# A change to a kernel

A Trainium2 kernel in raw Bass. Each change is traced through the code before it is run; then its result is given, and at the end why.

## The inputs

From the reference program:

~~~python
kernel_name = 'mk_xattn_ffn_d4_seqx_r8_5d6018'
~~~

The reference program's inputs, by name, type and shape:

~~~text
x: float32 [2, 512, 128]
ctx_768: float32 [2, 77, 96]
mask_BxS_bf1: bool [2, 512]
mask_BxS2_bf1: bool [2, 77]
mask_BxS2_bk0: bool [2, 77]
L0_xattn_Wq: float32 [128, 128]
L0_xattn_Wk: float32 [96, 128]
L0_xattn_Wv: float32 [96, 128]
L0_xattn_W_film_in: float32 [128, 256]
L0_xattn_b_film_in: float32 [256]
L0_xattn_W_film_out: float32 [128, 256]
L0_xattn_b_film_out: float32 [256]
L0_xattn_g_norm_in: float32 [128]
L0_xattn_b_norm_in: float32 [128]
L0_xattn_g_norm_out: float32 [128]
L0_xattn_b_norm_out: float32 [128]
L0_xattn_g_ffn: float32 [128]
L0_xattn_b_ffn: float32 [128]
L0_xattn_W1: float32 [128, 512]
L0_xattn_b1: float32 [512]
L0_xattn_W2: float32 [512, 128]
L0_xattn_b2: float32 [128]
L0_xattn_log_dt: float32 [128]
L0_xattn_A_re: float32 [128, 64]
L0_xattn_A_im: float32 [128, 64]
L0_xattn_C_re: float32 [128, 64]
L0_xattn_C_im: float32 [128, 64]
L0_xattn_D_skip: float32 [128]
L0_xattn_mod_gate: float32 []
L0_ffn_Wq: float32 [128, 1024]
L0_ffn_bq: float32 [1024]
L0_ffn_Wk: float32 [128, 1024]
L0_ffn_bk: float32 [1024]
L0_ffn_Wv: float32 [128, 1024]
L0_ffn_bv: float32 [1024]
L0_ffn_Wr: float32 [128, 16]
L0_ffn_br: float32 [16]
L0_ffn_Wo: float32 [256, 128]
L0_ffn_bo: float32 [128]
L1_xattn_Wq: float32 [128, 128]
L1_xattn_Wk: float32 [128, 96]
L1_xattn_Wv: float32 [128, 96]
L1_xattn_Wo: float32 [128, 128]
L1_ffn_signatures_raw: float32 [64, 128]
L1_ffn_knot_values: float32 [8]
L1_ffn_temperature: float32 [1]
L1_ffn_compress_w1: float32 [128, 32]
L1_ffn_compress_b1: float32 [32]
L1_ffn_compress_w2: float32 [32, 2]
L1_ffn_compress_b2: float32 [2]
L1_ffn_spline_w1: float32 [64, 2, 16]
L1_ffn_spline_b1: float32 [64, 16]
L1_ffn_spline_w2: float32 [64, 16, 1]
L1_ffn_spline_b2: float32 [64, 1]
L1_ffn_directions: float32 [64, 128]
L1_ffn_norm_gamma: float32 [128]
L1_ffn_norm_beta: float32 [128]
L1_ffn_output_scale: float32 [1]
L2_xattn_ln_x_g: float32 [96]
L2_xattn_ln_x_b: float32 [96]
L2_xattn_ln_l_g: float32 [128]
L2_xattn_ln_l_b: float32 [128]
L2_xattn_qn_g: float32 [64]
L2_xattn_kn_g: float32 [64]
L2_xattn_Wq: float32 [128, 128]
L2_xattn_Wkv: float32 [256, 96]
L2_xattn_Wlkv: float32 [256, 128]
L2_xattn_Wo: float32 [128, 128]
L2_xattn_bo: float32 [128]
L2_ffn_router_w: float32 [8, 128]
L2_ffn_expert_bias: float32 [8]
L2_ffn_w1: float32 [8, 256, 128]
L2_ffn_w3: float32 [8, 256, 128]
L2_ffn_w2: float32 [8, 128, 256]
L2_ffn_sw1: float32 [2, 256, 128]
L2_ffn_sw3: float32 [2, 256, 128]
L2_ffn_sw2: float32 [2, 128, 256]
L3_xattn_Wq: float32 [128, 1024]
L3_xattn_Wk: float32 [96, 1024]
L3_xattn_Wv: float32 [96, 1024]
L3_xattn_Wo: float32 [1024, 128]
L3_xattn_bo: float32 [128]
L3_ffn_W_fc: float32 [512, 128]
L3_ffn_ln_w: float32 [512]
L3_ffn_ln_b: float32 [512]
L3_ffn_W_proj: float32 [128, 512]
~~~

## The kernel

This version passes the check below. Parts that the changes do not touch are left out, as marked.

~~~python
import numpy as np
import concourse.bass as bass
from concourse import mybir
from contextlib import ExitStack
F32 = mybir.dt.float32
U32 = mybir.dt.uint32
I32 = mybir.dt.int32
U8 = mybir.dt.uint8
ALU = mybir.AluOpType
ACT = mybir.ActivationFunctionType
AX = mybir.AxisListType
P = 128
NB, S, D = 2, 512, 128
NT = NB * S // P
TB = S // P
NC, DC = 77, 96
TOK = NB * S
# ... lines 18 to 24 left out
NE, NSH, HE = 8, 2, 256
H3, D3 = 16, 64
# ... lines 27 to 57 left out
def program(nc, A, out):
    ctx = ExitStack()
    with ctx:
# ... lines 61 to 64 left out
        bank = [ctx.enter_context(nc.psum_tensor(f"bank{i}", [P, 512], F32)) for i in range(8)]
        arenaA, arenaB = sb("arenaA", P, 12288), sb("arenaB", P, 14592)
        def part(region, at, *shape):
            n = int(np.prod(shape))
            v = region[:, at:at + n]
            if len(shape) == 1:
                return v
            names = "abcd"[:len(shape)]
            return v.rearrange(f"p ({' '.join(names)}) -> p {' '.join(names)}", **dict(zip(names, shape)))
# ... lines 74 to 91 left out
        X = sb("X", P, NT, D)
        xn = sb("xn", P, NT, D)
        xnT = sb("xnT", P, TOK)
# ... lines 95 to 108 left out
        ln_moments, ln_rstd, ln_done = sem("ln_moments"), sem("ln_rstd"), sem("ln_done")
        ln_turned, ln_T = sem("ln_turned"), sem("ln_T")
# ... lines 111 to 129 left out
            def link(self, ins):
                self.n += 1
                ins.then_inc(self.s, 1)
                self.eng.wait_ge(self.s, self.n)
        def bc(col, *shape):
            while len(col.shape) < len(shape):
                col = col.unsqueeze(len(col.shape))
            return col.broadcast_to(list(shape))
# ... lines 138 to 145 left out
        def vec_moments(st, src, which=range(NB)):
            for b in which:
                for t in range(b * TB, (b + 1) * TB):
                    ins = nc.vector.bn_stats(stats[:, t, :], src[:, t, :])
                st.link(ins)
                vec_aggregate(b)
# ... lines 152 to 161 left out
        def vec_normalise(dve, i, src, dst, which=range(NB)):
            for b in which:
                dve.wait_ge(ln_rstd, NB * i + b + 1)
                for t in range(b * TB, (b + 1) * TB):
                    nc.vector.tensor_scalar(dst[:, t, :], src[:, t, :], mv[:, t, 0:1], rstd[:, t:t + 1],
                                            ALU.subtract, ALU.mult).then_inc(ln_done, 1)
        def vec_normalise_add(dve, i, src, g, which):
            for b in which:
# ... lines 170 to 172 left out
                for t in r:
                    nc.vector.scalar_tensor_tensor(tmp[:, t, :], src[:, t, :], mv[:, t, 0:1], g, ALU.subtract, ALU.mult).then_inc(ln_done, 1)
                for t in r:
                    dve.wait_ge(ln_done, NT * LN_ADDED[i - 1] + t + 1)
# ... lines 177 to 181 left out
        def pool_add_row(pool, row, after):
            pool.wait_ge(ln_done, after)
            nc.gpsimd.tensor_tensor(X[:], X[:], bm(row, NT), ALU.add).then_inc(row_added, 1)
        def pe_turn(pe, done, before, src, which=range(NB), banks=(0, 1)):
            for t in range(which[0] * TB, (which[-1] + 1) * TB):
                pe.wait_ge(done, before + t + 1)
                ins = nc.tensor.transpose(bank[banks[t // TB]][:, (t % TB) * P:(t % TB + 1) * P], src[:, t, :], ident)
                if t % TB == TB - 1:
                    ins.then_inc(ln_turned, 1)
# ... lines 191 to 193 left out
        def act_turned(act, n, scale=None, bias=None, which=range(NB), banks=(0, 1)):
            for b in which:
                act.wait_ge(ln_turned, NB * n + b + 1)
                dst = xnT[:, b * S:(b + 1) * S]
                if scale is None:
                    ins = nc.scalar.copy(dst, bank[banks[b]][:])
                elif bias is None:
                    ins = nc.scalar.activation(dst, bank[banks[b]][:], ACT.Copy, scale=scale)
                else:
                    ins = nc.scalar.activation(dst, bank[banks[b]][:], ACT.Identity, scale=scale, bias=bias)
                ins.then_inc(ln_T, 1)
# ... lines 205 to 226 left out
        xt = sb("xt", P, NT, D)
# ... lines 228 to 299 left out
        def pe_scores0(pe):
            for t in range(NT):
                if t == 0:
                    pe.wait_ge(ctx0_copy, 2 + H0)
                if t % TB == 0:
                    pe.wait_ge(ln_T, t // TB + 1)
# ... lines 306 to 343 left out
        def vec_weight0(dve, st, g):
# ... lines 345 to 347 left out
            nc.vector.tensor_tensor(w0[:, r], w0[:, r], bc(tmask[:, r], P, 2, H0), ALU.mult).then_inc(w_ready, 1)
# ... lines 349 to 354 left out
        def act_sums0(act, g):
            act.wait_ge(top_ready, g + 1)
            act.wait_ge(e0_ready, 2 * g + 2)
            for t in GROUPS[g]:
                for h in range(H0):
                    ins = nc.scalar.activation(s0[:, t, h, 0:KEEP], top0[:, t, h, :], ACT.Exp, scale=SC0, bias=nb0[:, t, h:h + 1],
                                               accum_out=sum0[:, t, h:h + 1])
# ... lines 362 to 533 left out
        def act_s4_columns(act):
# ... lines 535 to 537 left out
            A_(hh4[:, :, 0:LA // 2], vH[:, :, LA // 2:0:-1], ACT.Sin, scale=V["lowturn"], bias=V["qturn"]).then_inc(s4_act, 1)
# ... lines 539 to 543 left out
        def act_s4_turns(act):
            A_ = nc.scalar.activation
            act.wait_ge(s4_vec, V_GC)
            A_(gg4[:], gg4[:], ACT.Sin, scale=-TURN, bias=V["qturn"]).then_inc(s4_act, 1)
            act.wait_ge(s4_vec, V_GS)
            A_(sG, sG, ACT.Sin, scale=-TURN, bias=V["oturn"]).then_inc(s4_act, 1)
# ... lines 550 to 587 left out
        def pe_dft_x(pe, b, chunks):
            pe.wait_ge(*loaded["dft"])
            for q4 in chunks:
                pe.wait_ge(xk_ready, b * TB + q4 + 1)
# ... lines 592 to 655 left out
        def pool_skip(pool, st, b):
# ... lines 657 to 662 left out
            tt(tmp[:, r], tmp[:, r], xn[:, r], ALU.add).then_inc(skip_ready, 1)
# ... lines 664 to 676 left out
        def pe_ffn0_up(pe, b):
# ... lines 678 to 681 left out
            pe.wait_ge(ln_T, NB * 1 + b + 1)
# ... lines 683 to 696 left out
        def act_ffn0(act):
            n = 0
            for b in range(NB):
                act_turned(act, 1, V["g_ffn"], V["b_ffn"], [b])
                for c in range(4):
                    act.wait_ge(ff_mm, n + 1)
                    nc.scalar.activation(hT0[:, c, b * S:(b + 1) * S], bank[4 + n % 4][:], ACT.Gelu,
                                         bias=V["b1"][:, c:c + 1]).then_inc(ff_gelu, 1)
# ... lines 705 to 749 left out
        def pe_route(pe):
            for b in range(NB):
                pe.wait_ge(ln_T, NB * 2 + b + 1)
                nc.tensor.matmul(bank[2 + b][0:HF, :], wr, xnT[:, b * S:(b + 1) * S], start=True, stop=True).then_inc(route_pe, 1)
# ... lines 754 to 793 left out
        def act_route(act):
            act.wait_ge(route_vec, 2)
            nc.scalar.activation(dt2[:], dt2[:], ACT.Exp, accum_out=gsum[:]).then_inc(rt_exp, 1)
# ... lines 797 to 807 left out
        def pe_qk0(pe, b):
            pe.wait_ge(heads_ready, b + 1)
            pe.wait_ge(heads_act, b + 1)
            for pair in range(2):
                for w in range(2):
# ... lines 813 to 817 left out
                    nc.tensor.matmul(bank[2 + n % 4][:], wsel[:, b, w, 2 * pair:2 * pair + 2, :].rearrange("p j c -> p (j c)"),
                                     xnT[:, b * S:(b + 1) * S], start=True, stop=True).then_inc(qk_mm, 1)
# ... lines 820 to 828 left out
        def act_qk0(act):
            n = 0
            for b in range(NB):
                for pair in range(2):
                    for w, (dst, sc) in enumerate(((qT, DF ** -0.5), (kT, 1.0))):
                        act.wait_ge(qk_mm, n + 1)
                        nc.scalar.activation(dst[:, b, pair, :], bank[2 + n % 4][:], ACT.Identity, scale=sc,
                                             bias=bsel[:, b, pair, w:w + 1]).then_inc(qk_ready, 1)
# ... lines 837 to 905 left out
        def vec_attend0(dve, st):
            Vv = nc.vector
            for n in range(NU + 4):
                if n < NU:
                    t, pair = n // 2, n % 2
                    for i in range(2):
                        h = 2 * pair + i
                        dve.wait_ge(sc_mm, 2 * n + i + 1)
                        Vv.tensor_reduce(nmax0[:, t, h:h + 1], bank[2 * (n % 2) + i][:], AX.X, ALU.max, negate=True).then_inc(sc_max, 1)
                m = n - 1
                if 0 <= m < NU:
                    t, hs = m // 2, slice(2 * (m % 2), 2 * (m % 2) + 2)
                    dve.wait_ge(sc_exp, 2 * (m + 1))
                    Vv.reciprocal(rinv0[:, t, hs], rsum0[:, t, hs]).then_inc(rinv_ready, 1)
# ... lines 920 to 949 left out
        def act_attend0(act):
            for n in range(NU + 2):
# ... lines 952 to 957 left out
                if n < NU:
# ... lines 959 to 961 left out
                    for i in range(2):
                        h = 2 * pair + i
                        act.wait_ge(sc_max, 2 * n + i + 1)
                        nc.scalar.activation(pb0[:, n % 2, i, :], bank[2 * (n % 2) + i][:], ACT.Exp, bias=nmax0[:, t, h:h + 1],
                                             accum_out=rsum0[:, t, h:h + 1]).then_inc(sc_exp, 1)
# ... lines 967 to 972 left out
        def pool_bias(pool, i, row, ready):
            pool.wait_ge(ln_done, NT * (i + 1))
# ... lines 975 to 1007 left out
        def pe_l1x(pe):
            for b in range(NB):
                pe_turn(pe, ln_done, NT * 4, xn, [b])
                pe_spin(6, 2)
                pe.wait_ge(ln_T, NB * 3 + b + 1)
# ... lines 1013 to 1041 left out
        def act_l1x(act):
# ... lines 1043 to 1048 left out
            for t in range(NT):
                nc.scalar.activation(e1[:, t, :], s1[:, t, :], ACT.Exp, scale=r1[:, t // TB:t // TB + 1], bias=mx1[:, t:t + 1],
                                     accum_out=rs1[:, t:t + 1]).then_inc(e1_ready, 1)
# ... lines 1052 to 1058 left out
        def vec_l1x(dve, st):
# ... lines 1060 to 1076 left out
            Vv.tensor_tensor(mx1[:].rearrange("p (b q) -> p b q", b=NB), mx1[:].rearrange("p (b q) -> p b q", b=NB),
                             bc(r1[:], P, NB, TB), ALU.mult).then_inc(l1x_vec, 1)
            for b, r in enumerate(halves()):
# ... lines 1080 to 1086 left out
                vec_moments(st, X, [b])
# ... lines 1088 to 1107 left out
        def vec_sigs(dve, st):
# ... lines 1109 to 1115 left out
            st.link(Vv.tensor_reduce(sig[:, 0:NCL], sg.rearrange("p (c j) -> p c j", c=NCL), AX.X, ALU.add))
# ... lines 1117 to 1120 left out
            Vv.reciprocal(rden[:], rden[:]).then_inc(sig_ready, 1)
        def pe_l1f(pe):
            pe.wait_ge(sig_ready, 1)
            for b in range(NB):
                pe.wait_ge(ln_T, NB * 4 + b + 1)
                for q4 in range(TB):
                    t = b * TB + q4
                    ins = nc.tensor.matmul(bank[2 + b][:, q4 * NG:(q4 + 1) * NG], xnT[:, t * P:(t + 1) * P], sig[:], start=True, stop=True)
                ins.then_inc(l1f_pe, 1)
            for b in range(NB):
                nc.tensor.matmul(bank[4 + b][0:CMP, :], V["cw1"], xnT[:, b * S:(b + 1) * S], start=True, stop=True).then_inc(l1f_pe, 1)
# ... lines 1132 to 1141 left out
            for b in range(NB):
                pe.wait_ge(l1f_vec, 4 + b)
                for q4 in range(TB):
                    ins = nc.tensor.transpose(bank[b][0:NTL, q4 * P:(q4 + 1) * P], oh1[:, b * TB + q4, :], ident)
# ... lines 1146 to 1156 left out
        def act_l1f(act):
            act.wait_ge(l1f_vec, 1)
            nc.scalar.activation(sg, sc1[:, :, 0:NCL], ACT.Exp, scale=-1.0).then_inc(l1f_act, 1)
            for b in range(NB):
                act.wait_ge(l1f_pe, b + 3)
                nc.scalar.activation(hT1[:, b * S:(b + 1) * S], bank[4 + b][0:CMP, :], ACT.Gelu, bias=V["cb1"][0:CMP]).then_inc(l1f_act, 1)
# ... lines 1163 to 1165 left out
            nc.scalar.activation(sg, cand, ACT.Exp, scale=-1.0).then_inc(l1f_act, 1)
# ... lines 1167 to 1176 left out
        def vec_gates(st):
# ... lines 1178 to 1181 left out
            L(Vv.reciprocal(fr, sg))
            L(Vv.tensor_scalar(fr, fr, float(KN - 1), None, ALU.mult))
            L(Vv.tensor_tensor(pick[:, :, :, 1:], fr.unsqueeze(3).broadcast_to([P, NT, TPC, KN - 2]), row(V["iota8"][:, 1:KN - 1]), ALU.is_ge))
            L(Vv.tensor_reduce(lo, pick[:, :, :, 1:], AX.X, ALU.add))
# ... lines 1186 to 1188 left out
            L(Vv.tensor_reduce(vl, held, AX.X, ALU.add))
            L(Vv.tensor_tensor(held, pick, row(kd[:]), ALU.mult))
            L(Vv.tensor_reduce(dv, held, AX.X, ALU.add))
            L(Vv.tensor_tensor(dv, fr, dv, ALU.mult))
            L(Vv.tensor_tensor(ga, vl, dv, ALU.add))
        def first_best(st, vals, best, onehot):
            Vv = nc.vector
            rev = bm(V["rev8"], NT)
            st.link(Vv.tensor_reduce(best[:], vals[:], AX.X, ALU.max))
            st.link(Vv.tensor_tensor(onehot[:], vals[:], bc(best[:], P, NT, 8), ALU.is_equal))
            st.link(Vv.tensor_tensor(onehot[:], onehot[:], rev, ALU.mult))
            st.link(Vv.tensor_reduce(best[:], onehot[:], AX.X, ALU.max))
            st.link(Vv.tensor_tensor(onehot[:], onehot[:], bc(best[:], P, NT, 8), ALU.is_equal))
        def vec_l1f(dve, st):
# ... lines 1203 to 1213 left out
            for t in range(NT):
                ins = Vv.tensor_tensor(oh1[:, t].rearrange("p (c j) -> p c j", c=NCL), sc1[:, t, NCL:NG].rearrange("p (c j) -> p c j", c=NCL),
                                       bc(ocl[:, t], P, NCL, TPC), ALU.mult)
            st.link(ins)
            Vv.tensor_reduce(cand, oh1[:].rearrange("p t (c j) -> p t j c", c=NCL), AX.X, ALU.add).then_inc(l1f_vec, 1)
# ... lines 1219 to 1221 left out
            for r in halves():
                for t in range(r.start, r.stop):
                    ins = Vv.tensor_tensor(oh1[:, t].rearrange("p (c j) -> p c j", c=NCL), bm(osl[:, t], NCL), bc(ocl[:, t], P, NCL, TPC), ALU.mult)
# ... lines 1225 to 1227 left out
            for b, r in enumerate(halves()):
                dve.wait_ge(l1f_act, 9 + 2 * b)
                h, x, g = hh1[:, r], hx1[:, r], got[:, r]
                Vv.tensor_tensor(h, g[:, :, 0:G_], bc(comp[:, r, 0], P, TB, G_), ALU.mult)
                st.link(Vv.tensor_tensor(x, g[:, :, G_:2 * G_], bc(comp[:, r, 1], P, TB, G_), ALU.mult))
# ... lines 1233 to 1235 left out
                st.link(Vv.tensor_reduce(mag[:, r], h, AX.X, ALU.add))
                st.link(Vv.tensor_tensor(mag[:, r], mag[:, r], g[:, :, 4 * G_], ALU.add))
                st.link(Vv.tensor_scalar(mag[:, r], mag[:, r], V["oscale"], None, ALU.mult))
                for t in range(r.start, r.stop):
                    ins = Vv.scalar_tensor_tensor(xt[:, t, :], got[:, t, 4 * G_ + 1:TABW], mag[:, t:t + 1], xn[:, t, :], ALU.mult, ALU.add)
                st.link(ins)
                vec_moments(st, xt, [b])
# ... lines 1243 to 1268 left out
        sc2 = [part(v[:].rearrange("p t d -> p (t d)"), 0, TB * H2, NC) for v in (xt, xn)]
# ... lines 1270 to 1315 left out
        def vec_c2_squares(dve, st):
            dve.wait_ge(c2_copy, 2)
            st.link(nc.vector.tensor_tensor(sqc[:], kvc[:, :, 0:D], kvc[:, :, 0:D], ALU.mult))
            nc.vector.tensor_reduce(ssc[:].rearrange("p b h -> p (b h)"), sqc[:].rearrange("p b (h c) -> p (b h) c", h=H2), AX.X, ALU.add).then_inc(c2_stats, 1)
# ... lines 1320 to 1324 left out
        def vec_c2_scale(dve):
            dve.wait_ge(c2_powers, 2)
            for b in range(NB):
                kk = kvc[:, b, 0:D].rearrange("p (h c) -> p h c", h=H2)
                ins = nc.vector.tensor_tensor(kk, kk, bc(ssc[:, b], NC, H2, D2), ALU.mult)
# ... lines 1330 to 1338 left out
        def vec_latents(dve):
            dve.wait_ge(twice_ready, 2)
            for t in range(NT):
                nc.vector.tensor_scalar(tmp2[:, t, :], X[:, t, :], mv[:, t, 0:1], mv2[:, t:t + 1], ALU.subtract, ALU.mult).then_inc(ln_done, 1)
        def pe_qkv2(pe):
            at = NB * DC
            for t in range(NT):
                if t % TB == 0:
                    pe.wait_ge(ln_T, NB * 5 + t // TB + 1)
                if t >= 4:
                    pe.wait_ge(qkv2_copy, t - 3)
                nc.tensor.matmul(bank[2 + t % 4][:, 0:3 * D], xnT[:, t * P:(t + 1) * P], packed["l2"][:, at:at + 3 * D],
# ... lines 1351 to 1354 left out
            for w in range(2):
                for b in range(NB):
                    pe.wait_ge(qk2_scaled, b + 1)
                    for q4 in range(TB):
                        ins = nc.tensor.transpose(bank[2 * w + b][:, q4 * P:(q4 + 1) * P], qkv2[:, b * TB + q4, w * D:(w + 1) * D], ident)
                    ins.then_inc(qk2_turned, 1)
        def act_qkv2(act):
# ... lines 1362 to 1366 left out
            for w, (dst, g) in enumerate(((qT2, qn2[:]), (kT2, V["kn"]))):
# ... lines 1368 to 1370 left out
        def vec_qkv2(dve, st):
            for b in range(NB):
# ... lines 1373 to 1375 left out
                nc.vector.tensor_reduce(ss2[:, r].rearrange("p t g -> p (t g)"), sq2[:, r].rearrange("p t (g c) -> p (t g) c", c=D2),
                                        AX.X, ALU.add).then_inc(ss2_ready, 1)
            for b in range(NB):
                r = range(b * TB, (b + 1) * TB)
                dve.wait_ge(inv2_ready, b + 2)
                for t in r:
                    v = qkv2[:, t, 0:2 * D].rearrange("p (g c) -> p g c", c=D2)
                    ins = nc.vector.tensor_tensor(v, v, bc(inv2[:, t], P, 2 * H2, D2), ALU.mult)
# ... lines 1384 to 1395 left out
        def pe_attend2(pe):
            pe.wait_ge(c2_copy, 3)
            for b in range(NB):
                pe.wait_ge(qkT2_ready, b + 1)
                for q4 in range(TB):
                    for h in range(H2):
                        r, t = slice(D2 * h, D2 * (h + 1)), b * TB + q4
                        ins = nc.tensor.matmul(bank[4 + b * H2 + h][:, q4 * NC:(q4 + 1) * NC], qT2[r, t * P:(t + 1) * P], kcT[r, b, :],
                                               start=True, stop=True)
                        if q4 == TB - 1:
                            ins.then_inc(c2_mm, 1)
            pe.wait_ge(qkT2_ready, 4)
            for n in range(NT + 3):
# ... lines 1409 to 1415 left out
                if n == NT + 1:
                    pe_turn(pe, ln_done, NT * 8, xn, [0])
# ... lines 1418 to 1459 left out
        def vec_attend2(dve, st):
# ... lines 1461 to 1467 left out
            for b in range(NB):
                ins = Vv.tensor_reduce(nmb[:, b].rearrange("p h q -> p (h q)"), sc2[b], AX.X, ALU.max, negate=True)
            st.link(ins)
            for n in range(NT + 4):
                if n < NT:
                    for h in range(H2):
                        dve.wait_ge(a2_mm, H2 * n + h + 1)
                        ins = Vv.tensor_reduce(nma[:, n, h:h + 1], score2(n, h)[:], AX.X, ALU.max, negate=True)
# ... lines 1476 to 1478 left out
                if 0 <= t < NT:
                    dve.wait_ge(a2_cexp, t + 1)
                    st.link(Vv.tensor_reduce(rsb[:, t], pc2[:, t % 2], AX.X, ALU.add))
                    st.link(Vv.tensor_tensor(rsa[:, t], rsa[:, t], rsb[:, t], ALU.add))
                    Vv.reciprocal(ri2[:, t], rsa[:, t]).then_inc(rinv_ready, 1)
# ... lines 1484 to 1502 left out
                if n == TB + 3:
                    dve.wait_ge(x2_added, TB)
                    vec_moments(st, X, [0])
# ... lines 1506 to 1508 left out
                if n == NT:
                    vec_normalise(dve, 8, X, xn, [0])
        def act_attend2(act):
            for n in range(NT + 2):
# ... lines 1513 to 1518 left out
                if n < NT:
# ... lines 1520 to 1522 left out
                    for h in range(H2):
                        nc.scalar.activation(pb2[:, n % 2, h, :], score2(n, h)[:], ACT.Exp, bias=nm2[:, n, h:h + 1],
                                             accum_out=rsa[:, n, h:h + 1]).then_inc(a2_exp, 1)
                    act.wait_ge(a2_shift, n + 1)
                    nc.scalar.activation(pc2[:, n % 2], pc2[:, n % 2], ACT.Exp).then_inc(a2_cexp, 1)
# ... lines 1528 to 1534 left out
                    nc.scalar.copy(pcT2[0:NC, t % 2, :], bank[5][0:NC, 0:H2 * P]).then_inc(pc2_act, 1)
        def pool_attend2(pool):
            for n in range(NT):
                pool.wait_ge(a2_max, n + 1)
                if n >= 2:
                    pool.wait_ge(a2_turned, 3 * (n - 1))
                nc.gpsimd.tensor_tensor(pc2[:, n % 2], ctx2(n), bc(nm2[:, n, :], P, H2, NC), ALU.add).then_inc(a2_shift, 1)
        NX = NE + NSH
        WE = 3 * HE
# ... lines 1544 to 1554 stand in the diff
                if n == 0:
                    pe.wait_ge(ln_T, NB * 6 + 1)
                    pe.wait_ge(*loaded["moe"])
                if n == 2:
                    pe_turn(pe, ln_done, NT * 8, xn, [1], TURN8)
                    pe.wait_ge(ln_T, NB * 6 + 2)
                if n == 4:
                    for t in range(NT):
# ... lines 1563 to 1585 stand in the diff
            for n in range(4 * NX):
                if n % 2 == 0 and n < 4:
                    act_turned(act, 6, which=[n // 2], banks=TURN8)
# ... lines 1589 to 1595 stand in the diff
        def vec_best_two(dve, st):
            Vv = nc.vector
            dve.wait_ge(lg_mm, 1)
            st.link(Vv.tensor_tensor(lg[:], bank[7][:, 0:NT * NE].rearrange("p (t e) -> p t e", e=NE), bm(V["ebias"], NT), ALU.add))
            for t in range(NT):
                ins = Vv.max(m8[:, t, :], lg[:, t, :])
            st.link(ins)
            Vv.tensor_tensor(e2x[:], m8[:, :, 1], m8[:, :, 0], ALU.subtract).then_inc(lg_diff, 1)
        def vec_best_places(st):
# ... lines 1605 to 1608 left out
        def vec_best_weights(dve, st):
# ... lines 1610 to 1612 left out
            st.link(Vv.reciprocal(wa[:], wb[:]))
            st.link(Vv.tensor_tensor(wb[:], e2x[:], wa[:], ALU.mult))
        def vec_combine(st):
            Vv = nc.vector
            for i, (dst, w) in enumerate(((cw, wa), (cwb, wb))):
                st.link(Vv.tensor_tensor(dst[:], bm(V["iota8"], NT), bc(ixf[:, :, i], P, NT, NE), ALU.is_equal))
                st.link(Vv.tensor_tensor(dst[:], dst[:], bc(w[:], P, NT, NE), ALU.mult))
            st.link(Vv.tensor_tensor(cw[:], cw[:], cwb[:], ALU.add))
        def vec_moe(dve, st):
# ... lines 1622 to 1646 stand in the diff
                    vec_best_two(dve, st)
                if n == 5:
                    vec_best_places(st)
                if n == 6:
# ... lines 1651 to 1659 stand in the diff
        vws = part(packed["dft"], 0, 2, 2, NB, D)
        HB3 = [(0, 6), (6, 11), (11, 16)]
        p3 = part(arenaB, 0, 3, H3, NC)
        pT3 = part(arenaB, 3 * HK3, 2, CK3, P)
        mx3, sm3 = part(arenaB, 6400, 3, H3), part(arenaB, 6448, 3, H3)
        kv3_mm, kv3_copy, f3_mm, f3_copy, vw3_out, vw3_in = sem("kv3_mm"), sem("kv3_copy"), sem("f3_mm"), sem("f3_copy"), [sem("vw3_out_even"), sem("vw3_out_odd")], sem("vw3_in")
        s3_mm, s3_max, s3_exp, s3_norm, s3_turned, pT3_act, pT3_dve, y3_mm, x3_added = (
            sem(n) for n in ("s3_mm", "s3_max", "s3_exp", "s3_norm", "s3_turned", "pT3_act", "pT3_dve", "y3_mm", "x3_added"))
        def pe_fold3(pe, first, last):
            for n in range(first, last + 1):
# ... lines 1670 to 1676 left out
                if c >= first:
# ... lines 1678 to 1682 left out
                    for i, r in enumerate(rows):
                        nc.tensor.matmul(bank[4 + i][:, 0:NB * NC], V["wqT3"][r, cc], k3[r, c % 2, :], start=True, stop=True).then_inc(f3_mm, 1)
                    for b in range(NB):
                        for i, r in enumerate(rows):
# ... lines 1687 to 1690 left out
        def act_fold3(act, first, last):
            for n in range(first, last + 1):
# ... lines 1693 to 1700 left out
                if c >= first:
                    for i in range(2):
                        act.wait_ge(f3_mm, 4 * c + i + 1)
                        nc.scalar.activation(f3[:, :, 2 * c + i, :], bank[4 + i][:, 0:NB * NC].rearrange("p (b k) -> p b k", b=NB), ACT.Copy,
# ... lines 1705 to 1710 left out
        def sync_fold3(sp):
            for c in range(H3 // 2):
                sp.wait_ge(f3_copy, 4 * c + 4)
                for i in range(2):
                    h = 2 * c + i
                    for b in range(NB):
                        sp.dma_start(A["vw_scratch"][b, h * NC:(h + 1) * NC, :], vws[0:NC, c % 2, i, b]).then_inc(vw3_out[c % 2], 16)
            for c in range(2):
                sp.wait_ge(vw3_out[c], 16 * H3)
            full = HK3 // P
            for b in range(NB):
# ... lines 1722 to 1738 stand in the diff
                t = n - 2
                if 0 <= t < NT:
                    pe.wait_ge(s3_norm, t + 1)
                    pf = p3[:, t % 3].rearrange("p h k -> p (h k)")
                    for g in range(3):
                        if t:
                            if g < 2:
# ... lines 1746 to 1751 stand in the diff
                        ins.then_inc(s3_turned, 1)
                if n == NT + 2:
                    pe.wait_ge(s3_exp, 3 * NT)
                    pe_turn(pe, ln_done, NT * 10, xn, [0])
                t = n - 3
# ... lines 1757 to 1762 stand in the diff
                        w = min(P, HK3 - c * P)
                        ins = nc.tensor.matmul(bank[6 + t % 2][:, 0:P], pT3[0:w, t % 2, c, :], vw3[0:w, t // TB, c, :],
                                               start=(c == 0), stop=(c == CK3 - 1))
# ... lines 1766 to 1774 stand in the diff
                    for i, (h0, h1) in enumerate(HB3):
                        act.wait_ge(s3_max, 3 * n + i + 1)
                        for h in range(h0, h1 if i < 2 else h0):
                            ins = nc.scalar.activation(p3[:, n % 3, h, :], bank[i][:, (h - h0) * NC:(h - h0 + 1) * NC], ACT.Exp,
                                                       bias=mx3[:, n % 3, h:h + 1], accum_out=sm3[:, n % 3, h:h + 1])
                        if i == 2:
                            ins = nc.scalar.activation(p3[:, n % 3, h0:h1, :], p3[:, n % 3, h0:h1, :], ACT.Exp)
                        ins.then_inc(s3_exp, 1)
                t = n - 2
                if 0 <= t < NT:
                    for g in range(2):
                        act.wait_ge(s3_turned, 3 * t + g + 1)
                        if t >= 2:
                            act.wait_ge(y3_mm, t - 1)
# ... lines 1789 to 1795 stand in the diff
                        dve.wait_ge(s3_turned, 3 * (n - 2))
                    for i, (h0, h1) in enumerate(HB3):
                        dve.wait_ge(s3_mm, 3 * n + i + 1)
                        s = bank[i][:, 0:(h1 - h0) * NC].rearrange("p (h k) -> p h k", k=NC)
                        ins = Vv.tensor_reduce(mx3[:, n % 3, h0:h1], s, AX.X, ALU.max, negate=True)
                        if i == 2:
                            st.link(ins)
# ... lines 1803 to 1815 stand in the diff
                    dve.wait_ge(s3_turned, 3 * t + 3)
                    if t >= 2:
                        dve.wait_ge(y3_mm, t - 1)
                    Vv.tensor_copy(pT3[:, t % 2, 8, :], bank[5][:, 0:P])
                    Vv.tensor_copy(pT3[0:LASTW, t % 2, 9, :], bank[5][0:LASTW, P:2 * P]).then_inc(pT3_dve, 1)
                t = n - 4
                if 0 <= t < NT:
                    if t == 0:
# ... lines 1824 to 1826 left out
                if n == 5 + (TB - 1):
                    dve.wait_ge(x3_added, TB)
                    vec_moments(st, X, [0])
                if n == 6 + (TB - 1):
                    vec_normalise(dve, 10, X, xn, [0])
# ... lines 1832 to 1844 left out
        def act_weights3(act):
            act.wait_ge(*loaded["l3f"])
            for i in range(2):
                ins = nc.scalar.activation(arenaB[:, 4928 + HID3 * i:4928 + HID3 * (i + 1)], tern[i], ACT.Abs, accum_out=wsum[:, i:i + 1])
# ... lines 1849 to 1857 left out
        def vec_gamma3(dve, st):
            dve.wait_ge(w3_act, 2)
            st.link(nc.vector.tensor_scalar(wgam[:], wgam[:], 1.0 / HID3, 1e-6, ALU.mult, ALU.add))
            nc.vector.reciprocal(wgam[:], wgam[:]).then_inc(w3_act, 1)
# ... lines 1862 to 1872 left out
        def pe_l3f(pe):
            pe.wait_ge(tern_ready, 1)
            for n in range(NT + 4):
                if n < NT:
                    if n == TB:
                        pe_turn(pe, ln_done, NT * 10, xn, [1])
                    pe.wait_ge(ln_T, NB * 8 + n // TB + 1)
                    if n >= 2:
                        pe.wait_ge(g3_ready, n - 1)
                    nc.tensor.matmul(bank[2 + n % 2][:], xnT[:, n * P:(n + 1) * P], V["wfcT"], start=True, stop=True).then_inc(h3_mm, 1)
# ... lines 1883 to 1901 left out
        def act_l3f(act):
            for n in range(NT + 3):
                if n < NT:
                    if n % TB == 0:
                        act_turned(act, 8, which=[n // TB])
# ... lines 1907 to 1911 left out
                if 0 <= t < NT:
# ... lines 1913 to 1915 left out
                    for c in range(2):
                        ins = nc.scalar.activation(g3T[:, t % 3, c * P:(c + 1) * P], bank[4 + 2 * (t % 2)][:, c * P:(c + 1) * P], ACT.Identity,
                                                   scale=V["ln3w"][:, c:c + 1], bias=V["ln3b"][:, c:c + 1])
# ... lines 1919 to 1924 left out
        def vec_l3f(dve, st):
            Vv = nc.vector
            for n in range(NT + 4):
# ... lines 1928 to 1937 left out
                if n == 1:
                    vec_normalise(dve, 10, X, xn, [1])
# ... lines 1940 to 1955 left out
        def _(sp):
            sync_loads(sp)
            sync_fold3(sp)
            for b, q0, q1 in STORES:
                sp.wait_ge(x4_added, b * TB + q1)
                for g, r in enumerate(quarters()):
# ... lines 1962 to 1964 left out
        def _(pe):
            pe_dt(pe)
            pe_ctx0(pe)
            pe_turn(pe, ln_done, NT * 0, xn)
# ... lines 1969 to 1989 left out
            pe_turn(pe, ln_done, NT * 1, tmp2, [0])
            pe_ffn0_up(pe, 0)
            pe_turn(pe, ln_done, NT * 1, tmp2, [1])
# ... lines 1993 to 1998 left out
            pe_turn(pe, ln_done, NT * 3, xn)
# ... lines 2000 to 2006 left out
            pe_turn(pe, ln_done, NT * 5, xn)
            pe_l1f(pe)
            pe_spin(1, 5, S)
            pe_turn(pe, ln_done, NT * 7, tmp2)
# ... lines 2011 to 2016 left out
        def _(act):
            st = Steps(act, act_step)
            act_ctx0(act)
            act_turned(act, 0)
# ... lines 2021 to 2065 left out
            act_turned(act, 2)
# ... lines 2067 to 2070 left out
            act_turned(act, 4)
            act_l1f(act)
            act_turned(act, 5, V["lnl_g"], V["lnl_b"])
# ... lines 2074 to 2119 left out
        def _(dve):
            st = Steps(dve, dve_step)
            dve.wait_ge(*loaded["cols"])
            vec_moments(st, X, [0])
            vec_dt(dve)
            vec_moments(st, X, [1])
            vec_dt_row(dve)
            vec_normalise(dve, 0, X, xn)
# ... lines 2128 to 2154 left out
            vec_normalise(dve, 1, xt, tmp2, [0])
            vec_xt(dve, st, 1, range(2))
            vec_normalise(dve, 1, xt, tmp2, [1])
            vec_ffn0(dve, st)
            vec_normalise(dve, 3, X, xn)
# ... lines 2160 to 2162 left out
            vec_normalise(dve, 4, X, xn, [1])
            vec_l1x(dve, st)
            vec_normalise(dve, 5, X, xn)
            vec_l1f(dve, st)
            for b in range(NB):
                vec_normalise_add(dve, 2, xt, V["gam1"], [b])
                dve.wait_ge(x_final, NB + b + 1)
                vec_moments(st, X, [b])
            vec_latents(dve)
            vec_qkv2(dve, st)
# ... lines 2173 to 2181 stand in the diff
            vec_l3f(dve, st)
def _packed(I):
    f = np.float32
    def pad(a):
        a = np.asarray(a, f)
        o = np.zeros((P, a.shape[1]), f)
        o[:a.shape[0]] = a
        return o
# ... lines 2190 to 2241 left out
    it["moe"] = np.concatenate([np.concatenate([w1[e].T, w3[e].T, chunks(w2[e].T)], 1) for e in range(NE + NSH)], 1)
# ... lines 2243 to 2268 left out
~~~

## The check

Each version is built for the chip and then run in the instruction-level simulator with its race detector on. The run must end, and the outputs must be finite and agree with the reference within bounds. A version can fail by a data race, a semaphore race, a deadlock, NaN or inf, wrong values, a read of memory that it has not written, or a refusal by the build. The simulator fills memory that was never written with NaN and refuses most reads of bytes that still belong to an earlier tile.

## Change 1, to the kernel above

~~~diff
--- before.py
+++ after.py
@@ -1544,11 +1544,15 @@
         lg, m8, ix8, ixf = sb("lg", P, NT, NE), sb("m8", P, NT, 8), sb("ix8", P, NT, 8, dt=U32), sb("ixf", P, NT, 8)
         e2x, wa, wb = sb("e2x", P, NT), sb("wa", P, NT), sb("wb", P, NT)
         cw, cwb = sb("cw", P, NT, NE), sb("cwb", P, NT, NE)
-        hid2 = part(arenaB, 0, 2, 2, S)
-        sil2 = part(arenaB, 2048, 3, S)
+        hid2 = part(arenaB, 6528, 2, 2, S)
+        xt_flat = xt[:].rearrange("p t d -> p (t d)")
+        sil2 = [part(arenaB, 8576, S), part(xt_flat, 0, S), part(xt_flat, S, S)]
         lg_mm, lg_diff, lg_exp = sem("lg_mm"), sem("lg_diff"), sem("lg_exp")
         up_mm, silu_ready, hid_ready, down_mm, moe_added = sem("up_mm"), sem("silu_ready"), sem("hid_ready"), sem("down_mm"), sem("moe_added")
-        EXPERTS = (NE,) + tuple(range(NE)) + (NE + 1,)
+        LATER = tuple(range(NE)) + (NE + 1,)
+        STEPS2 = [(NE, 0), (NE, 1)] + [(e, 0) for e in LATER] + [(e, 1) for e in LATER]
+        FIRST_DONE = 1 + len(LATER)
+        TURN_AT, AHEAD3 = 30, {32: (0, 0), 33: (0, 1), 34: (0, 2), 35: (1, 2), 36: (1, 0), 37: (1, 1)}
         TURN8 = (0, 7)
         def pe_moe(pe):
             for n in range(4 * NX + 2):
@@ -1563,23 +1567,27 @@
                         ins = nc.tensor.matmul(bank[7][:, t * NE:(t + 1) * NE], xnT[:, t * P:(t + 1) * P], V["router"], start=True, stop=True)
                     ins.then_inc(lg_mm, 1)
                 if n < 4 * NX:
-                    e, b, c = EXPERTS[n // 4], n // 2 % 2, n % 2
+                    (e, b), c = STEPS2[n // 2], n % 2
                     w = V["moe"][:, e * WE:(e + 1) * WE]
                     if n >= 2:
                         pe.wait_ge(hid_ready, n - 1)
                     nc.tensor.matmul(bank[n % 2][:], w[:, c * P:(c + 1) * P], xnT[:, b * S:(b + 1) * S], start=True, stop=True).then_inc(up_mm, 1)
                     nc.tensor.matmul(bank[2 + n % 2][:], w[:, HE + c * P:HE + (c + 1) * P], xnT[:, b * S:(b + 1) * S],
                                      start=True, stop=True).then_inc(up_mm, 1)
+                if n == TURN_AT:
+                    pe_turn(pe, ln_done, NT * 9, xn, [0], TURN3)
+                if n in AHEAD3:
+                    pe_scores3_ahead(pe, n - min(AHEAD3), *AHEAD3[n])
                 if n >= 3 and n % 2 == 1:
                     m = (n - 3) // 2
-                    e = EXPERTS[m // 2]
+                    e = STEPS2[m][0]
                     w = V["moe"][:, e * WE:(e + 1) * WE]
                     pe.wait_ge(hid_ready, 2 * m + 2)
-                    if m >= 3:
-                        pe.wait_ge(moe_added, m - 2)
+                    if m >= 2:
+                        pe.wait_ge(moe_added, m - 1)
                     for q4 in range(TB):
                         for c in range(2):
-                            ins = nc.tensor.matmul(bank[4 + m % 3][:, q4 * P:(q4 + 1) * P], hid2[:, m % 2, c, q4 * P:(q4 + 1) * P],
+                            ins = nc.tensor.matmul(bank[4 + m % 2][:, q4 * P:(q4 + 1) * P], hid2[:, m % 2, c, q4 * P:(q4 + 1) * P],
                                                    w[:, 2 * HE + c * P:2 * HE + (c + 1) * P], start=(c == 0), stop=(c == 1))
                     ins.then_inc(down_mm, 1)
         def act_moe(act):
@@ -1589,7 +1597,9 @@
                 act.wait_ge(up_mm, 2 * n + 1)
                 if n >= 3:
                     act.wait_ge(hid_ready, n - 2)
-                nc.scalar.activation(sil2[:, n % 3, :], bank[n % 2][:], ACT.Silu).then_inc(silu_ready, 1)
+                nc.scalar.activation(sil2[n % 3], bank[n % 2][:], ACT.Silu).then_inc(silu_ready, 1)
+                if n == TURN_AT:
+                    act_turned(act, 7, which=[0], banks=TURN3)
         def pool_moe(pool):
             pool.wait_ge(lg_diff, 1)
             nc.gpsimd.tensor_tensor(e2x[:], V["euler"].broadcast_to([P, NT]), e2x[:], ALU.pow).then_inc(lg_exp, 1)
@@ -1622,25 +1632,25 @@
             Vv = nc.vector
             for n in range(4 * NX + 4):
                 if n < 4 * NX:
-                    b, c, m = n // 2 % 2, n % 2, n // 2
+                    c, m = n % 2, n // 2
                     dve.wait_ge(silu_ready, n + 1)
                     dve.wait_ge(up_mm, 2 * n + 2)
                     if m >= 2:
                         dve.wait_ge(down_mm, m - 1)
-                    Vv.tensor_tensor(hid2[:, m % 2, c, :], sil2[:, n % 3, :], bank[2 + n % 2][:], ALU.mult).then_inc(hid_ready, 1)
+                    Vv.tensor_tensor(hid2[:, m % 2, c, :], sil2[n % 3], bank[2 + n % 2][:], ALU.mult).then_inc(hid_ready, 1)
                 if n >= 4 and n % 2 == 0:
                     m = (n - 4) // 2
-                    e, b = EXPERTS[m // 2], m % 2
+                    e, b = STEPS2[m]
                     dve.wait_ge(down_mm, m + 1)
                     if m >= 2:
                         dve.wait_ge(moe_added, m - 1)
                     if e < NE:
                         for q4 in range(TB):
                             t = b * TB + q4
-                            ins = Vv.scalar_tensor_tensor(X[:, t, :], bank[4 + m % 3][:, q4 * P:(q4 + 1) * P], cw[:, t, e:e + 1], X[:, t, :],
+                            ins = Vv.scalar_tensor_tensor(X[:, t, :], bank[4 + m % 2][:, q4 * P:(q4 + 1) * P], cw[:, t, e:e + 1], X[:, t, :],
                                                           ALU.mult, ALU.add)
                     else:
-                        ins = Vv.tensor_tensor(X[:, b * TB:(b + 1) * TB, :], bank[4 + m % 3][:].rearrange("p (q d) -> p q d", d=D),
+                        ins = Vv.tensor_tensor(X[:, b * TB:(b + 1) * TB, :], bank[4 + m % 2][:].rearrange("p (q d) -> p q d", d=D),
                                                X[:, b * TB:(b + 1) * TB, :], ALU.add)
                     ins.then_inc(moe_added, 1)
                 if n == 4:
@@ -1651,9 +1661,15 @@
                     vec_best_weights(dve, st)
                 if n == 7:
                     vec_combine(st)
+                if n == 2 * FIRST_DONE + 5:
+                    dve.wait_ge(moe_added, FIRST_DONE + 1)
+                    vec_moments(st, X, [0])
+                if n == 2 * FIRST_DONE + 7:
+                    vec_normalise(dve, 9, X, xn, [0])
+                if n in AHEAD3:
+                    vec_shift3(dve, st, n - min(AHEAD3), *AHEAD3[n])
                 if n == 4 * NX:
-                    dve.wait_ge(moe_added, 2 * NX - 1)
-                    vec_moments(st, X, [0])
+                    vec_norm3(dve, st, 0)
         f3 = part(arenaB, 9400, NB, H3, NC)
         vw3 = part(arenaB, 11864, NB, CK3, D)
         k3, v3 = part(packed["dft"], 1024, 2, NB * NC), part(packed["dft"], 1024 + 2 * NB * NC, 2, NB * NC)
@@ -1722,17 +1738,53 @@
                 sp.dma_start(vw3[:, b, 0:full, :], A["vw_scratch"][b, 0:full * P, :].rearrange("(c p) d -> p c d", p=P)).then_inc(vw3_in, 16)
                 sp.dma_start(vw3[0:HK3 - full * P, b, full, :], A["vw_scratch"][b, full * P:HK3, :]).then_inc(vw3_in, 16)
         TURN3 = (6, 7)
+        def pe_scores3_ahead(pe, s, t, i):
+            if s == 0:
+                pe.wait_ge(vw3_in, 16 * 4)
+                pe.wait_ge(ln_T, NB * 7 + 1)
+            if s >= 2:
+                pe.wait_ge(s3_max, s - 1)
+            h0, h1 = HB3[i]
+            nc.tensor.matmul(bank[6 + s % 2][:, 0:(h1 - h0) * NC], xnT[:, t * P:(t + 1) * P],
+                             f3[:, 0, h0:h1, :].rearrange("p h k -> p (h k)"), start=True, stop=True).then_inc(s3_mm, 1)
+        def vec_shift3(dve, st, s, t, i):
+            h0, h1 = HB3[i]
+            dve.wait_ge(s3_mm, s + 1)
+            v = bank[6 + s % 2][:, 0:(h1 - h0) * NC].rearrange("p (h k) -> p h k", k=NC)
+            ins = nc.vector.tensor_reduce(mx3[:, t, h0:h1], v, AX.X, ALU.max, negate=True)
+            if t == 0 or i == 2:
+                st.link(ins)
+                ins = nc.vector.tensor_tensor(p3[:, t, h0:h1, :], v, bc(mx3[:, t, h0:h1], P, h1 - h0, NC), ALU.add)
+            ins.then_inc(s3_max, 1)
+        def vec_norm3(dve, st, t):
+            Vv = nc.vector
+            dve.wait_ge(s3_exp, 3 * t + 3)
+            h0 = HB3[2][0] if t else 0
+            st.link(Vv.tensor_reduce(sm3[:, t % 3, h0:H3], p3[:, t % 3, h0:H3, :], AX.X, ALU.add))
+            st.link(Vv.reciprocal(sm3[:, t % 3], sm3[:, t % 3]))
+            Vv.tensor_tensor(p3[:, t % 3], p3[:, t % 3], bc(sm3[:, t % 3], P, H3, NC), ALU.mult).then_inc(s3_norm, 1)
+        def act_exps3_ahead(act):
+            act.wait_ge(s3_max, 3)
+            nc.scalar.activation(p3[:, 0], p3[:, 0], ACT.Exp).then_inc(s3_exp, 3)
+            h0, h1 = HB3[2]
+            act.wait_ge(s3_max, 4)
+            nc.scalar.activation(p3[:, 1, h0:h1, :], p3[:, 1, h0:h1, :], ACT.Exp).then_inc(s3_exp, 1)
+            for i, (h0, h1) in enumerate(HB3[:2]):
+                act.wait_ge(s3_max, 5 + i)
+                for h in range(h0, h1):
+                    ins = nc.scalar.activation(p3[:, 1, h, :], bank[6 + i][:, (h - h0) * NC:(h - h0 + 1) * NC], ACT.Exp,
+                                               bias=mx3[:, 1, h:h + 1], accum_out=sm3[:, 1, h:h + 1])
+                ins.then_inc(s3_exp, 1)
         def pe_attend3(pe):
-            pe.wait_ge(vw3_in, 16 * 4)
-            for n in range(NT + 3):
-                if n in (0, 2):
-                    pe_turn(pe, ln_done, NT * 9, xn, [n // 2], TURN3)
-                if n in (0, TB):
-                    pe.wait_ge(ln_T, NB * 7 + n // TB + 1)
+            for n in range(2, NT + 3):
+                if n == TB:
+                    pe.wait_ge(s3_exp, 3 * 2)
+                    pe_turn(pe, ln_done, NT * 9, xn, [1], TURN3)
+                    pe.wait_ge(ln_T, NB * 7 + 2)
                 if n < NT:
                     b = n // TB
                     for i, (h0, h1) in enumerate(HB3):
-                        if n:
+                        if n > 2:
                             pe.wait_ge(s3_exp, 3 * (n - 1) + i + 1)
                         nc.tensor.matmul(bank[i][:, 0:(h1 - h0) * NC], xnT[:, n * P:(n + 1) * P],
                                          f3[:, b, h0:h1, :].rearrange("p h k -> p (h k)"), start=True, stop=True).then_inc(s3_mm, 1)
@@ -1746,6 +1798,8 @@
                                 pe.wait_ge(pT3_act, 2 * (t - 1) + g + 1)
                             else:
                                 pe.wait_ge(pT3_dve, t)
+                        elif g:
+                            pe.wait_ge(moe_added, 2 * NX - 2 + g)
                         for c in range(4 * g, min(4 * g + 4, CK3)):
                             w = min(P, HK3 - c * P)
                             ins = nc.tensor.transpose(bank[3 + g][0:w, (c % 4) * P:(c % 4 + 1) * P], pf[:, c * P:c * P + w], ident)
@@ -1757,6 +1811,8 @@
                 if 0 <= t < NT:
                     pe.wait_ge(pT3_act, 2 * t + 2)
                     pe.wait_ge(pT3_dve, t + 1)
+                    if t == 0:
+                        pe.wait_ge(s3_exp, 3 + 2)
                     if t >= 2:
                         pe.wait_ge(x3_added, t - 1)
                     for c in range(CK3):
@@ -1766,9 +1822,10 @@
                     ins.then_inc(y3_mm, 1)
         LASTW = HK3 - (CK3 - 1) * P
         def act_attend3(act):
-            for n in range(NT + 2):
-                if n in (0, 2):
-                    act_turned(act, 7, which=[n // 2], banks=TURN3)
+            act_exps3_ahead(act)
+            for n in range(2, NT + 2):
+                if n == TB:
+                    act_turned(act, 7, which=[1], banks=TURN3)
                 if n < NT:
                     if n >= 3:
                         act.wait_ge(s3_turned, 3 * (n - 2))
@@ -1789,7 +1846,7 @@
                         nc.scalar.copy(pT3[:, t % 2, 4 * g:4 * g + 4, :], bank[3 + g][:].rearrange("p (c q) -> p c q", q=P)).then_inc(pT3_act, 1)
         def vec_attend3(dve, st):
             Vv = nc.vector
-            for n in range(NT + 4):
+            for n in range(2, NT + 4):
                 if n < NT:
                     if n >= 3:
                         dve.wait_ge(s3_norm, n - 2)
@@ -1803,13 +1860,12 @@
                             ins = Vv.tensor_tensor(p3[:, n % 3, h0:h1, :], s, bc(mx3[:, n % 3, h0:h1], P, h1 - h0, NC), ALU.add)
                         ins.then_inc(s3_max, 1)
                 t = n - 1
-                if 0 <= t < NT:
-                    dve.wait_ge(s3_exp, 3 * t + 3)
-                    h0, h1 = HB3[2]
-                    st.link(Vv.tensor_reduce(sm3[:, t % 3, h0:h1], p3[:, t % 3, h0:h1, :], AX.X, ALU.add))
-                    st.link(Vv.reciprocal(sm3[:, t % 3], sm3[:, t % 3]))
-                    Vv.tensor_tensor(p3[:, t % 3], p3[:, t % 3], bc(sm3[:, t % 3], P, H3, NC), ALU.mult).then_inc(s3_norm, 1)
-                if n == 1:
+                if t < NT:
+                    vec_norm3(dve, st, t)
+                if n == 2:
+                    dve.wait_ge(moe_added, 2 * NX)
+                    vec_moments(st, X, [1])
+                if n == 3:
                     vec_normalise(dve, 9, X, xn, [1])
                 t = n - 2
                 if 0 <= t < NT:
@@ -2173,9 +2229,6 @@
             vec_attend2(dve, st)
             vec_normalise(dve, 8, X, xn, [1])
             vec_moe(dve, st)
-            vec_normalise(dve, 9, X, xn, [0])
-            dve.wait_ge(moe_added, 2 * NX)
-            vec_moments(st, X, [1])
             vec_attend3(dve, st)
             dve.wait_ge(x3_added, NT)
             vec_tile_moments(st, X, NT - 1)
~~~

### Trace

1. Hunks in order.
 - Buffers: `hid2` moves to arenaB 6528..8575, `sil2[0]` to 8576..9087, and `sil2[1]`, `sil2[2]` to xt 0..511 and 512..1023. `EXPERTS` becomes `STEPS2`, with `FIRST_DONE` = 10.
 - pe_moe: new order, down banks 4 + m%2 instead of m%3, a turn at n=30, score matmuls at n=32..37 in banks 6 and 7.
 - act_moe: list `sil2`, `act_turned(7,[0])` at n=30. vec_moe: same banks, moments at n=25, normalise at n=27, `vec_shift3` at 32..37, `vec_norm3` at 40.
 - New helpers `pe_scores3_ahead`, `vec_shift3`, `vec_norm3`, `act_exps3_ahead`. The attend3 loops start at n=2.
 - Main vector program: three lines removed.

2. Step order. NX = 10, so 4·NX = 40 and m runs 0..19. m=0 is (8,0), m=1 is (8,1), m=2..10 are (0..7,9) on b=0, and m=11..19 are the same on b=1. Every expert meets both halves once. b=0 is complete after m=10, so `moe_added` = 11 = `FIRST_DONE + 1`. The addition for m is issued at n=2m+4, hence m=10 at n=24, and n=25 has the wait for 11 behind it.
 Combine weights `cw` are made at n=7. Expert 0 is m=2, added at n=8, the old position too. The n==4 block still follows the m=0 addition. x[1] is first needed at PE n=2, which follows its turn at n=2.

3. Does the two-bank down rotation hold? Down m at PE n=2m+3 waits `moe_added >= m-1`, so addition m-2 has read bank 4 + m%2. Vector issues addition m-2 at its n=2m, and needs only `hid_ready` up to 2m there, whose up matmuls PE issued by n=2m. Before it, vector at n=2m waits `silu_ready` 2m+1, from Act n=2m, and `up_mm` for n=2m, issued at PE n=2m. `down_mm >= m-1` there is down m-2, issued at PE n=2m-1. No cycle. PE at n=2m+3 also needs `hid_ready` 2m+2, vector n=2m+1, later than that addition.

4. Turn at n=30. Vector normalises b=0 at n=27, so `ln_done` 72+1..4 comes after vector n=27. Who wrote `ln_done` before? Call 8 gave 64..72 and call 9 starts at 72 = NT*9. Fine. PE n=30 waits for vector n=27, whose needs are up to PE n=27; `down_mm` for m=10 comes at PE n=23. No cycle. `pe_turn` uses `banks[0]` = 6. Bank 6's earlier users: with old m%3 it was a down bank, now unused in MoE. Bank 7: router logits, read at vector n=4 by `vec_best_two`. Bank 6 last held y2 in attend2, long before.
 xn[b=0] is overwritten at n=27: pe_turn 8 reads of xn[0] preceded `ln_T` 13. xn normalised with `ln_rstd` NB*9+0+1 = 19, from left-out Act/Pool lines. The old order of moments was b=0, then b=1, and still is; `vec_moments` links stats. Whether Act or Pool does rstd is in unprinted lines; its position is not altered in the diff. If it sat on the scalar queue in program order, it would need a hunk; none appears, and `vec_aggregate` feeds it. In the kernel `pool_bias` sits on Pool, and `e2x` power runs on Pool, so a Pool rstd, queued after `pool_moe`'s single op, suits. The deciding lines are left out.

5. xnT[b=0] is overwritten at Act n=30 after `ln_turned` 15. Its MoE readers are up matmuls with b=0, m≤10, n≤21, and PE's turn at n=30 follows them in queue; matmuls complete in order, so the transpose increment covers them. `ln_turned` count: NB*7+0+1 = 15, the next turn. Act n=30 waits at PE n=30: act silu 30 first, then the turn. PE up matmul 30 precedes the turn. PE n=32 waits `ln_T` 15 from Act n=30. Fine.
 `ln_T` numbering: act_turned 6 gave 13 and 14.

6. Scores ahead. s=0..5: (0,0),(0,1),(0,2),(1,2),(1,0),(1,1). s=0 writes bank 6, which Act read at its turn (`ln_T`>=15 waited). s=1 writes bank 7: logits read before, and `hid_ready` waits cover `lg_mm` readers. s=2 waits `s3_max` 1, s=3 waits 2, s=4 waits 3, s=5 waits 4. Vector s is at n=32+s, after PE n=32+s; PE s waits for vector s-2. No cycle.
 The scores need f3, read at PE n=32 after `vw3_in` 64. The fold must be finished earlier on PE and Act, as f3 and vw3 are. `pe_fold3` call positions are left out; previously `pe_attend3` waited after pe_moe, so fold could lie before or after pe_moe. The old arenaB hid2 (0..2047) does not touch f3 (9400..11863) or vw3. If fold calls were after pe_moe, n=32 would hang; no hunk moves them. `act_fold3(act, first, last)` takes ranges, which suits filling attend2 gaps. `pe_fold3` uses bank 4 + i among others; its calls may lie in attend2 or before it. Its placement is not decidable here.

7. Memory of the early p3. p3 = 3·16·77 = 3696 floats, arenaB 0..3695. pT3 from 3696, HK3=1232, 2·10·128 = 2560 to 6255. mx3 6400..6447, sm3 6448..6495. hid2 6528..8575, sil2[0] 8576..9087, f3 9400. All disjoint. Vector writes p3 at n=32 in 0..1231, free of hid2.
 Were 6528..9087 in use by attend2 or fold? The old hid2/sil2 covered 0..3583. The fold's live operands are `k3`, `v3`, `vws`, all in packed["dft"]. Attend2 buffers in the arena are not printed; vector's first hid2 write follows all attend2 vector work. wqT3 and others sit in V. No printed line places anything there.

8. xt as `sil2[1]`, `sil2[2]`: `sc2` uses xt and xn from 0 for 4·H2·77 floats, as context scores. `ctx2(n)` is read by Pool in attend2, ending in `a2_shift`; Act waits `a2_shift` before pc2 exps, so Act's MoE writes follow. Vector reads of sc2 for b=0 precede too. xt's later use in attend3 or the final norm: `vec_normalise` there uses X and xn. MoE's silu writes finish before them.

9. ACT ahead of attend3. Vector issues s3_max: s=0,1,2 give 3; Act exps p3[:,0] in one go, `then_inc(s3_exp, 3)`. For t=0, every slice got the link and the add, so all 16 heads are shifted. For t=1, i=2 is s=3 (bank 7, `s3_max` 4), added into p3. i=0 is s=4 in bank 6, i=1 is s=5 in bank 7: Act reads `bank[6 + i]`, matching. `s3_max` 5 and 6 match. The s=5 bank 7 write waited `s3_max` 4, after vector's read of s=3. mx3[:,1] is written by the reduce that increments.
 Race on s=4,5: does vector reduce and Act read the same bank at once? Act waits for the reduce. Overlap between s=5 reduce (bank 7) and Act on bank 6 is allowed.

10. Norm. Vector n=40 calls `vec_norm3(0)`: s3_exp>=3, reduces all heads, h0=0. Act exps run after act_moe's n=39, which waits `up_mm` 79 only. At n=40 vector issues addition m=18, n=42 addition 19. `vec_norm3` comes after addition 18. Fine. Vector attend3 n=2: t=1 norm waits s3_exp 6; `h0` = 11, sm3 0..10 from accum_out. Right. Order of increments: the t=0 +3, then +1, +1, +1 from Act only.
 `s3_norm` t=0 →1, t=1 →2. vector n=3 waits `s3_norm` 1.

11. pe_attend3 from n=2. Scores n=2 go to banks 0, 1, 2 without a wait. Banks 0 and 1 held up for n=38, 39, read by Act silu; bank 2 by vector n=38. PE's down m=19 waited `hid_ready` 40, which follows silu 39 and the hid product 38. Closed. `s3_mm` values: n=2 gives 7..9; vector waits 3n+i+1 = 7. Match. Then t=0: g=0 transposes to bank 3, last read as up bank by hid product 39, closed. g=1 writes bank 4, waits moe_added 19, addition m=18 in bank 4. g=2 writes bank 5, waits 20, m=19. Match. pT3_dve, tables ordered as before.
 Deadlock test: vector n=2 of attend3 is after all MoE additions, so no dependence.

12. y at PE n=3, t=0, goes to bank 6 and waits `s3_exp` 5, i.e. Act's read of bank 6 (i=0: fifth count). Correct. t=1 to bank 7 at n=4: n==TB=4 waits s3_exp 6 first, then turns b=1 into `TURN3` bank 7. PE n=4 turn waits `ln_done` 77..80 from vector n=3. Vector n=3 first does n=3 reductions, needing s3_mm 10..12 (PE n=3), then norm3(2) needing Act n=2. PE n=3 transposes t=1 need s3_norm 2, vector n=2. y t=0 at PE n=3 needs pT3_dve 1: vector's copy for t=0 is at n=t+? Printed: `t = n - 2` for attend3 vector uses in the copy block, so n=2 gives t=0, after moments; PE n=2 transposed it. No cycle. Bank 7 then: Act's turned copy, `ln_T` 16 is waited before y t=1.
 xnT[b=1] overwritten at Act n=4: readers were MoE ups. xn[1] overwrite at n=3 is after the pe_turn 8 reads.
 The pass-through residual: y t=0 is added into X by vector n=4, after moments of [1] and [0]. `vec_normalise` of b=0 read X at n=27, before. vec_normalise b=1 at n=3.

13. Act n=3 waits `s3_turned` 3 for p3 slot 0, and n=2 uses slot 2, fresh. Act attend3 at n=4 turns before exps 4, needing PE's turn issued at n=4, needing vector n=3. Closed.

14. Weighing. All printed counters and banks close. What remains is unprinted: the fold's place, the rstd engine, and attend2's arena buffers. The riskiest new access is the t=0 value matmul into bank 6 while Act reads score (1,0); `pe.wait_ge(s3_exp, 3 + 2)` closes it. The forecast is a pass, with a hang or race as the remaining risk.

Verdict before the run: it passes the check (chance of passing: 77 in 100).

### Result

The version failed with a data race.

~~~text
RaceCondition: Single-core race (core 0)
READ(X) without proper synchronization with prior op WRITE(X) which is DVE instruction #954, but this READ is only synchronized with DVE instructions through #953.
Prior Instruction I-5940 : DVE TensorScalarPtr wait:S[moe_added]>=1 out=[dt.float32@X_set:[[1024, 128], [1, 128]]] in=[dt.float32@bank4_set:[[512, 128], [1, 128]], dt.float32@cw_set:[[64, 128], [1, 1]], dt.float32@X_set:[[1024, 128], [1, 128]]] op0=AluOpType.mult reverse0=False op1=AluOpType.add reverse1=False apply_transpose=False is_tensor_scalar_addr=False is_scalar_tensor_tensor=True is_tensor_tensor_scan=False negate_second_output=False 
Current Instruction I-5954 : DVE TensorScalarPtr wait:S[moe_added]>=2 out=[dt.float32@X_set:[[1024, 128], [1, 128]]] in=[dt.float32@bank5_set:[[512, 128], [1, 128]], dt.float32@cw_set+1:[[64, 128], [1, 1]], dt.float32@X_set:[[1024, 128], [1, 128]]] op0=AluOpType.mult reverse0=False op1=AluOpType.add reverse1=False apply_transpose=False is_tensor_scalar_addr=False is_scalar_tensor_tensor=True is_tensor_tensor_scan=False negate_second_output=False 
~~~

## Trying a fix

The prior operation is expert 0's addition (`bank4`, `cw` offset 0, wait 1): m=2. The current one (`bank5`, `cw+1`, wait 2) is m=3. Both update `X[:, 0, :]`. In the old `EXPERTS` order the halves alternated, so the last writer of the same X tiles was addition m-2, and `dve.wait_ge(moe_added, m - 1)` covered it. `STEPS2` puts m=2..10 all on b=0 and m=11..19 on b=1, so the last writer is now m-1, whose increment makes the count m. At m=3, count 2 covers only m=0 and 1. Write #954 is m=2's first tile; #953 is the hidden product before it. The wait must be for m. The order is the change's purpose, so the wait is the place. The moments' waits, 11 and 20, are already full.

~~~diff
--- before.py
+++ after.py
@@ -1644,5 +1644,5 @@
                     dve.wait_ge(down_mm, m + 1)
                     if m >= 2:
-                        dve.wait_ge(moe_added, m - 1)
+                        dve.wait_ge(moe_added, m)
                     if e < NE:
                         for q4 in range(TB):
~~~

Each addition from m=2 now waits for every earlier one, including the last write of its own X tiles. The m earlier increments come from the same vector queue, so the wait needs nothing later and closes no cycle; counts stay unchanged. A pass is likely. The remaining risk is a fault this early race hid: the unprinted place of the fold and of the rstd work, or earlier users of the moved arena ranges. Chance of passing: 80 in 100.

The patched version passed the check.

The run confirms the one-line patch; it was not run on a chip. It cures the fault, and gives up no part of the change. "the last writer is now m-1" is false at two steps of its range: at m=2 it is m=0 and at m=11 it is m=1, so the wait is stricter than needed there. No other printed place needs mending.

## Why change 1 failed

The deciding rule comes from the message: the checker wants a read after a write ordered even on one engine. Alternating halves gave that before the change. The Trainium skill's Vector page says that the DRAIN does not make such a read safe, yet one intervening Vector op removed the stale reads it measured. Here tiles 1 to 3 and two products intervene, so a chip would likely be unharmed (not run).

The trace in hindsight. Step 3 went wrong. It quoted PE's wait on `moe_added` and Vector's on `down_mm` only for the reuse of `bank[4 + m % 2]` and for cycles, and its "needs only `hid_ready`" passes over the addition's own wait on `moe_added`. The other operand of the addition, `X[:, t, :]`, read and written in one accumulation, was never followed from one step to the next. Step 2 had listed "m=2..10" on b=0 and stopped at completeness.

The removed line `e, b = EXPERTS[m // 2], m % 2` was the printed clue that the halves used to alternate. The `st.link(...)` calls around dependent Vector ops elsewhere also showed that the kernel orders such pairs explicitly.

Not every later step was open. Before m=15, 16 and 19 an `st.link` in `vec_shift3` or `vec_norm3`, issued after addition m-1, already waits for a later Vector instruction; m=4 to 10, 12 to 14, 17 and 18 had no such cover (not run separately).

Step 14's "All printed counters and banks close" was therefore false for `moe_added`. A slip in step 4: normalisation call 8 gives `ln_done` 65 to 72, not 64 to 72. A slip in step 10: `act_moe` at n=39 waits for `hid_ready` 37 as well as `up_mm` 79. Steps 5 and 12 name only the up matmuls as MoE readers of `xnT` and leave out the router's matmuls at n=4, which read both halves; these come earlier in PE's queue than the turns, so nothing follows from it.

To carry over. When a change reorders steps that accumulate into a shared buffer, find for each step the last earlier step that wrote the same slice, and compare its increment with the waits ahead of the step, on the same engine too. Off TensorE, a wait that reaches back only to step m-2 is enough only where step m-1 wrote another slice, or where some other wait or an explicit drain orders that pair.
